# A change to a kernel

A Trainium2 kernel in raw Bass for eight cores. Each change is traced through the code before it is run; then its result is given, and at the end why.

## The inputs

From the reference program:

~~~python
kernel_name = 'mk_recurrent_d1_jaxref_1024_c9a68d'
def setup_inputs(seed: int = 0):
    np.random.seed(seed)
    _w = jnp.asarray
    def _L0_attn_setup():
        import jax, jax.numpy as jnp
        import numpy as np
        B, L, E, H, G, W, D = (2, 4096, 1024, 16, 2, 256, 64)
        def _rope(q, k, sin, cos):
            qe, qo = (q[..., ::2], q[..., 1::2])
            ke, ko = (k[..., ::2], k[..., 1::2])
            q_rot = jnp.concatenate([qe * cos - qo * sin, qe * sin + qo * cos], axis=-1)
            k_rot = jnp.concatenate([ke * cos - ko * sin, ke * sin + ko * cos], axis=-1)
            return (q_rot, k_rot)
        key = jax.random.key(seed)
        ks = jax.random.split(key, 8)
        kv_dim = E // (H // G)
        s = 0.02
        return {'x': jax.random.normal(ks[0], (B, L, E), jnp.float32), 'Wq1': jax.random.normal(ks[1], (E, E), jnp.float32) * s, 'Wq2': jax.random.normal(ks[2], (E, E), jnp.float32) * s, 'Wk1': jax.random.normal(ks[3], (E, kv_dim), jnp.float32) * s, 'Wk2': jax.random.normal(ks[4], (E, kv_dim), jnp.float32) * s, 'Wv': jax.random.normal(ks[5], (E, kv_dim), jnp.float32) * s, 'Wout': jax.random.normal(ks[6], (E, E), jnp.float32) * s, 'bout': jnp.zeros((E,), jnp.float32), 'lq1': jnp.full((D,), 0.1, jnp.float32), 'lk1': jnp.full((D,), 0.1, jnp.float32), 'lq2': jnp.full((D,), -0.1, jnp.float32), 'lk2': jnp.full((D,), -0.1, jnp.float32)}
    _L0_attn_in = _L0_attn_setup()
    def _L0_ffn_setup():
        import jax, jax.numpy as jnp
        import numpy as np
        DIM = 1024
        HIDDEN = 3072
        SCALE = 1.0 / 127.0
        def _dequant(w_int, dtype):
            return w_int.astype(dtype) * jnp.asarray(SCALE, dtype)
        key = jax.random.key(seed)
        k_x, k_g, k_u, k_d = jax.random.split(key, 4)
        x = jax.random.normal(k_x, (4, 2048, DIM), dtype=jnp.float32)
        w_gate = jax.random.randint(k_g, (HIDDEN, DIM), -127, 128, dtype=jnp.int32)
        w_up = jax.random.randint(k_u, (HIDDEN, DIM), -127, 128, dtype=jnp.int32)
        w_down = jax.random.randint(k_d, (DIM, HIDDEN), -127, 128, dtype=jnp.int32)
        return {'x': x, 'w_gate': w_gate, 'w_up': w_up, 'w_down': w_down}
    _L0_ffn_in = _L0_ffn_setup()
    _d = {
        "L0_attn_x": _L0_attn_in["x"],
        "L0_attn_Wq1": _L0_attn_in["Wq1"],
        "L0_attn_Wq2": _L0_attn_in["Wq2"],
        "L0_attn_Wk1": _L0_attn_in["Wk1"],
        "L0_attn_Wk2": _L0_attn_in["Wk2"],
        "L0_attn_Wv": _L0_attn_in["Wv"],
        "L0_attn_Wout": _L0_attn_in["Wout"],
        "L0_attn_bout": _L0_attn_in["bout"],
        "L0_attn_lq1": _L0_attn_in["lq1"],
        "L0_attn_lk1": _L0_attn_in["lk1"],
        "L0_attn_lq2": _L0_attn_in["lq2"],
        "L0_attn_lk2": _L0_attn_in["lk2"],
        "L0_ffn_w_gate": _L0_ffn_in["w_gate"],
        "L0_ffn_w_up": _L0_ffn_in["w_up"],
        "L0_ffn_w_down": _L0_ffn_in["w_down"],
    }
    _x0 = _d["L0_attn_x"]
    _d["L0_attn_x"] = jax.random.normal(jax.random.fold_in(jax.random.key(seed), 1), (2, 16384, 1024), dtype=_x0.dtype)
    del _x0
    return _d
~~~

## The kernel

This version passes the check below. Parts that the changes do not touch are left out, as marked.

~~~python
import numpy as np
from contextlib import ExitStack
import concourse.bass as bass
import concourse.mybir as mybir
from concourse.bass_utils import run_bass_kernel_spmd
F32 = mybir.dt.float32
BF16 = mybir.dt.bfloat16
I32 = mybir.dt.int32
AF = mybir.ActivationFunctionType
ALU = mybir.AluOpType
AX = mybir.AxisListType
B, L, E, H, G, W, D = 2, 16384, 1024, 16, 2, 256, 64
HID = 3072
# ... lines 14 to 16 left out
AW = 2176
ACH = AW // 128
TGRP = 512
NGRP = QPC // TGRP
EPS = 1e-5
# ... lines 22 to 32 stand in the diff
NT = 2 * NW
# ... lines 34 to 51 left out
    t, half = divmod(j, 2)
# ... lines 53 to 63 left out
def build_nc():
# ... lines 65 to 70 left out
    wq_f = ap("wq_f", [NPS * 128, 2048], F32, "ExternalInput")
    wout = ap("wout", [E, E], F32, "ExternalInput")
    bout = ap("bout", [1, E], F32, "ExternalInput")
    lvec = ap("lvec", [1, 256], F32, "ExternalInput")
    wgu_i = ap("wgu_i", [24 * 128, 2048], I32, "ExternalInput")
    wd_i = ap("wd_i", [HID, E], I32, "ExternalInput")
    tcos = ap("tcos", [128, AW], F32, "ExternalInput")
    tsin = ap("tsin", [128, AW], F32, "ExternalInput")
    iden = ap("iden", [128, 128], F32, "ExternalInput")
    out = ap("out", [QPC, E], F32, "ExternalOutput")
    scr_gu = ap("scr_gu", [24 * 128, 2048], BF16, "Internal")
    scr_b = ap("scr_b", [3, E], BF16, "Internal")
    scr_q = ap("scr_q", [ACH, 128, 2, 1024], BF16, "Internal")
    with ExitStack() as ctx:
        sb = lambda n, s, d: ctx.enter_context(nc.sbuf_tensor(n, s, d))
        mksem = lambda n: ctx.enter_context(nc.semaphore(n))
        ident_sb = sb("ident_sb", [128, 128], BF16)
        zbias = sb("zbias", [128, 1], F32)
        epsb = sb("epsb", [128, 1], F32)
# ... lines 90 to 108 stand in the diff
        s_lb = mksem("s_lb")
        s_le = mksem("s_le")
        s_lc = mksem("s_lc")
        s_bo = mksem("s_bo")
# ... lines 113 to 119 stand in the diff
        s_amv = mksem("s_amv")
# ... lines 121 to 125 left out
        s_axv = mksem("s_axv")
        s_pj = mksem("s_pj")
        s_r1 = mksem("s_r1")
        s_r2 = mksem("s_r2")
        s_q1 = mksem("s_q1")
# ... lines 131 to 153 stand in the diff
            rstd = sb1("rstd", [128, NCK], F32)
            abias = sb1("abias", [128, NCK], F32)
            lv_sb = sb1("lv_sb", [1, 256], F32)
            dots = sb1("dots", [1, 130], F32)
            bo_sb = sb1("bo_sb", [128, 8], F32)
            bsp = [sb1(f"bsp{i}", [128, 8], BF16) for i in range(3)]
# ... lines 160 to 165 left out
            def chunk_src(i):
                if i < ACH:
# ... lines 168 to 191 stand in the diff
                    e.dma_start(out=ident_sb[:], in_=iden).then_inc(s_iden, 16)
                    def rsqrt(i):
                        e.wait_ge(s_amv, i + 1)
                        e.tensor_tensor(ve[:, i:i + 1], mvb[:, i, 1:2], epsb[:], ALU.add).then_inc(s_ave, 1)
                        e.wait_ge(s_ave, i + 1)
# ... lines 197 to 203 stand in the diff
                    e.wait_ge(s_bs, 1)
                    e.tensor_tensor(brem[0][:], bo_sb[:], bsp[0][:], ALU.subtract).then_inc(s_bs, 1)
                    e.wait_ge(s_bs, 2)
                    e.tensor_copy(bsp[1][:], brem[0][:]).then_inc(s_bs, 1)
                    e.wait_ge(s_bs, 3)
# ... lines 209 to 233 stand in the diff
                        if i >= 4:
                            e.wait_ge(s_axe, i - 3)
                        e.dma_start(out=xa_f32[i % 4][:], in_=chunk_src(i)).then_inc(s_xa[i % 4], 16)
# ... lines 237 to 251 stand in the diff
                            for i in range(4):
# ... lines 253 to 312 stand in the diff
                        e.wait_ge(s_axe, i + 1)
                        if i >= 2:
                            e.wait_ge(s_axv, i - 1)
                        for k in range(8):
                            ins = e.transpose(ps_x[i % 2][:, k, :], xa_tm[i % 2][:, k * 128:(k + 1) * 128],
                                              ident_sb[:])
                            if k == 7:
                                ins.then_inc(s_axt, 1)
# ... lines 321 to 327 stand in the diff
                        for half, ps in ((0, ps_e), (1, ps_o)):
                            for k in range(8):
                                w = wk_sb[:, k, half * 128:half * 128 + 128] if p == 0 else \
                                    wq_sb[:, p - 1, k, half * 128:half * 128 + 128]
                                ins = e.matmul(ps[pp % 2][:, 0:tn], w, xna_fm[tb % 2][:, k, 0:tn],
                                               start=(k == 0), stop=(k == 7))
                                if half == 1 and k == 7:
# ... lines 335 to 341 stand in the diff
                        for j in range(nj):
                            for k in range(8):
                                ins = e.matmul(ps_v[:, j * 128:(j + 1) * 128],
                                               xna_fm[tb % 2][:, k, j * 128:(j + 1) * 128], wv_sb[:, k, :],
                                               start=(k == 0), stop=(k == 7))
# ... lines 347 to 362 stand in the diff
                                     start=True, stop=True).then_inc(s_lb, 1)
                @blk.vector
                def _(e):
                    def stats(i):
                        buf = xa_f32[i % 4]
                        e.wait_ge(s_xa[i % 4], 16 * (i // 4 + 1))
                        e.bn_stats(bnb[:, i % 2, 0:6], buf[:, 0:512])
                        e.bn_stats(bnb[:, i % 2, 6:12], buf[:, 512:1024]).then_inc(s_ast, 1)
                        e.wait_ge(s_ast, i + 1)
                        e.bn_aggr(mvb[:, i, :], bnb[:, i % 2, :]).then_inc(s_amv, 1)
                    def shift(i):
                        e.wait_ge(s_ars, i + 1)
                        e.scalar_tensor_tensor(abias[:, i:i + 1], mvb[:, i, 0:1], -1.0, rstd[:, i:i + 1],
                                               ALU.mult, ALU.mult).then_inc(s_abi, 1)
                    def rope(tb, p):
# ... lines 378 to 388 stand in the diff
                        if pp >= 1:
                            e.wait_ge(s_q2, pp)
                        e.tensor_tensor(rt[2][:, 0:tn], pe, sn, ALU.mult)
                        e.tensor_tensor(rt[3][:, 0:tn], po, cs, ALU.mult).then_inc(s_r2, 1)
                    e.memset(zbias[:], 0.0)
                    e.memset(epsb[:], EPS)
                    e.memset(mhalf[:], -0.5)
# ... lines 396 to 421 stand in the diff
                            e.wait_ge(s_lc, 1)
                            e.tensor_scalar(lamt[:, 5:6], lamt[:, 4:5], 0.8, None, ALU.add).then_inc(s_lc, 1)
# ... lines 424 to 427 left out
                            for i in range(4):
                                ins = e.tensor_scalar(lamc[:, 2 * i + 1:2 * i + 2], lamt[:, 6:7], -1.0, None,
                                                      ALU.mult)
                                if i == 3:
                                    ins.then_inc(s_lamc, 1)
                @blk.scalar
                def _(e):
                    def normalise(i):
                        e.wait_ge(s_xa[i % 4], 16 * (i // 4 + 1))
                        e.wait_ge(s_abi, i + 1)
                        if i >= 2:
                            e.wait_ge(s_axt, i - 1)
                        e.activation(xa_tm[i % 2][:], xa_f32[i % 4][:], AF.Identity,
                                     bias=abias[:, i:i + 1], scale=rstd[:, i:i + 1]).then_inc(s_axe, 1)
                    def evict_x(i):
                        e.wait_ge(s_axt, i + 1)
                        e.activation(chunk_dst(i), ps_x[i % 2][:], AF.Identity,
                                     bias=zbias[:], scale=1.0).then_inc(s_axv, 1)
                    def convert(t):
                        e.wait_ge(s_ci[t % 3], 16 * (t // 3 + 1))
                        src = cin[t % 3][:]
# ... lines 449 to 502 stand in the diff
        s_st = mksem("s_st")
# ... lines 504 to 515 left out
        s_s = mksem("s_s")
# ... lines 517 to 529 left out
        with ExitStack() as c2:
            sb2 = lambda n, s, d: c2.enter_context(nc.sbuf_tensor(n, s, d))
# ... lines 532 to 538 stand in the diff
            mvb2 = sb2("mvb2", [128, 2], F32)
            ve2 = sb2("ve2", [128, 1], F32)
            rstd2 = sb2("rstd2", [128, 1], F32)
            abias2 = sb2("abias2", [128, 1], F32)
            tnh = [sb2(f"tnh{i}", [128, TGRP], F32) for i in range(2)]
# ... lines 544 to 550 stand in the diff
            rl = sb2("rl", [128, 4, 8], F32)
            p_sb = [sb2(f"p_sb{i}", [128, 2, 2, 256], BF16) for i in range(4)]
# ... lines 553 to 564 left out
                return (dd // 8) * 56 + 48 + dd % 8
# ... lines 566 to 577 stand in the diff
                        e.wait_ge(s_ve, c + 1)
                        if c >= 1:
                            e.wait_ge(s_xe, c)
# ... lines 581 to 586 stand in the diff
                        i = 4 * (u % 2)
                        p4 = p_sb[u % 4][:].rearrange("p h b k -> p (h b) k")
                        e.tensor_tensor(p4, p4, rl[:, (u // 2) % 4, i:i + 4].unsqueeze(2).to_broadcast([128, 4, 256]),
                                        ALU.mult).then_inc(s_sc, 1)
                    def add_x(j):
                        t, half = divmod(j, 2)
                        e.wait_ge(s_pr, j + 1)
                        e.wait_ge(s_xw[t % 3], 16 * (t // 3 + 1))
                        w = xw[t % 3][:, half * 512:(half + 1) * 512]
# ... lines 596 to 601 stand in the diff
                            signs((s - 2) // 2)
                            scale(s - 2)
# ... lines 604 to 607 left out
                def _(e):
                    def load_tile(i):
# ... lines 610 to 622 stand in the diff
                        e.dma_start(out=xw[t % 3][:],
                                    in_=x_ffn[t * 128:(t + 1) * 128, :]).then_inc(s_xw[t % 3], 16)
                    def store(t):
# ... lines 626 to 637 stand in the diff
                        if s % 16 == 10 and 2 <= (s + 22) // 16 < ACH:
                            load_q((s + 22) // 16)
# ... lines 640 to 651 left out
                def _(e):
                    def scores(u):
# ... lines 654 to 661 stand in the diff
                            for h in range(2):
# ... lines 663 to 667 left out
                                if p == 1 and h == 1:
                                    ins.then_inc(s_s, 1)
# ... lines 670 to 680 left out
                    def gate(i):
# ... lines 682 to 684 left out
                        e.wait_ge(s_w[i % 3], 16 * (i // 3 + 1))
# ... lines 686 to 699 left out
                    def down(dd, part):
                        grp, r = divmod(dd, 8)
                        tt, half = divmod(r, 2)
# ... lines 703 to 709 stand in the diff
# ... lines 710 to 718 left out
                    def transposes(u):
                        v = u // 2
                        e.wait_ge(s_A, u + 1)
                        if u % 2 == 0 and v >= 1:
                            e.wait_ge(s_Te, v)
                        for h in range(2):
                            for kb in range(2):
                                ins = e.transpose(ps_t[:, kb, h, u % 2, :],
                                                  d_sb[u % 4][:, h, kb * 128:(kb + 1) * 128], ident_sb[:])
                                if h == 1 and kb == 1:
                                    ins.then_inc(s_T, 1)
# ... lines 730 to 734 left out
                    def values(qd):
                        n = qd // 4
                        e.wait_ge(s_Te, 2 * qd + 2)
                        for kb in range(2):
                            for g in range(2):
                                ins = e.matmul(ps_m[64 * g:64 * g + 64, :],
                                               v_tm[:, n + kb, 64 * g:64 * g + 64],
                                               dT_sb[qd % 2][:, kb, g, :, :].rearrange("p a b -> p (a b)"),
                                               start=(kb == 0), stop=(kb == 1))
                                if kb == 1 and g == 1:
                                    ins.then_inc(s_av, 1)
                    def project_out(j):
                        t, half = divmod(j, 2)
# ... lines 748 to 753 stand in the diff
                            ins = e.matmul(ps_m[:], a_sb[t % 3][:, k, :],
                                           wout_sb[:, k, half * 512:(half + 1) * 512],
# ... lines 756 to 789 left out
                def _(e):
                    def maxima(u):
                        e.wait_ge(s_s, u + 1)
                        for h in range(2):
                            e.tensor_reduce(negm[:, u % 4, 2 * h:2 * h + 2], ps_s[(2 * u + h) % 3][:],
                                            AX.X, ALU.max, negate=True).then_inc(s_mx, 1)
# ... lines 796 to 800 left out
                    def combine(u):
# ... lines 802 to 804 left out
                        e.tensor_tensor(d_sb[u % 4][:], p_sb[u % 4][:, :, 0, :], p_sb[u % 4][:, :, 1, :],
                                        ALU.add).then_inc(s_A, 1)
# ... lines 807 to 814 left out
                    def gate_out(j):
# ... lines 816 to 819 left out
                        e.scalar_tensor_tensor(g, ps_m[:], C_DOWN, g, ALU.mult, ALU.mult).then_inc(s_pr, 1)
                    def evict_x(c):
                        e.wait_ge(s_xt, c + 1)
                        e.tensor_copy(xn_fm[(c // 4 + 1) % 2][:, :, (c % 4) * 128:(c % 4 + 1) * 128],
                                      ps_mx).then_inc(s_xv, 1)
                    def gate_in(s):
                        e.wait_ge(s_th, s + 1)
                        if is_m(s):
# ... lines 828 to 830 left out
                            e.scalar_tensor_tensor(u_sb[i % 2][:], tnh[s % 2][:], 1.0, ps_f[gate_use(i) % 3][:],
                                                   ALU.add, ALU.mult).then_inc(s_u, 1)
                        else:
# ... lines 834 to 837 left out
                            e.scalar_tensor_tensor(g_sb[t % 3][:, half * 512:(half + 1) * 512], tnh[s % 2][:], 1.0,
                                                   ps_f[down_use(dd) % 3][:], ALU.add, ALU.mult).then_inc(s_u, 1)
# ... lines 840 to 844 left out
                    def stats(c):
                        e.wait_ge(s_x, 16 * (c + 1))
                        e.bn_stats(bnb2[:, 0:6], xc[:, 0:512])
                        e.bn_stats(bnb2[:, 6:12], xc[:, 512:1024]).then_inc(s_st, 1)
# ... lines 849 to 940 left out
    wq_f = np.concatenate([_k_major(w, even(range(4 * s, 4 * s + 4)) + odd(range(4 * s, 4 * s + 4)))
                           for w in (wq1, wq2) for s in range(4)], axis=0)
# ... lines 943 to 973 left out
~~~

## The check

Each version is built for the chip and then run in the instruction-level simulator with its race detector on. The run must end, and the outputs must be finite and agree with the reference within bounds. A version can fail by a data race, a semaphore race, a deadlock, NaN or inf, wrong values, a read of memory that it has not written, or a refusal by the build. The simulator fills memory that was never written with NaN and refuses most reads of bytes that still belong to an earlier tile.

## Change 1, to the kernel above

~~~diff
--- before.py
+++ after.py
@@ -22,11 +22,24 @@
 INV127 = 1.0 / 127.0
 C_GATE = 0.5 * INV127
 C_DOWN = 0.25 * INV127 ** 3
-TB = [(0, 512), (512, 512), (1024, 512), (1536, 512), (2048, 128)]
+TB = [(0, 128), (128, 512), (640, 512), (1152, 512), (1664, 512)]
 NTB = len(TB)
 NCK = ACH + 4
 NPS = 8
-NCV = 2 + NPS + 24
+NPP = 9 * NTB
+NG1 = 20
+NCV = 2 + NPS + NG1
+WV_T = 1 + NPS
+def chunk_slot(i):
+    return 9 * ((i - 1) // 4) + 2 * ((i - 1) % 4) + 1
+def conv_slot(t):
+    return t - 1 if t <= WV_T else 9 + (9 * (t - WV_T - 1)) // 5
+STATS_AT = {chunk_slot(i) - 5: i for i in range(1, NCK) if chunk_slot(i) >= 5}
+SHIFT_AT = {p + 1: i for p, i in STATS_AT.items()}
+XT_AT = {chunk_slot(i): i for i in range(1, NCK)}
+LOADX_AT = {chunk_slot(i) - 9: i for i in range(1, NCK) if chunk_slot(i) >= 9}
+CONV_AT = {conv_slot(t): t for t in range(1, NCV)}
+assert len(CONV_AT) == NCV - 1 and max(CONV_AT) < NPP
 SPG = 32
 NST = SPG * NGRP
 NU = NST
@@ -90,19 +103,22 @@
         mhalf = sb("mhalf", [128, 1], F32)
         ones1 = sb("ones1", [1, 128], F32)
         ones3 = sb("ones3", [3, 128], BF16)
-        bias3 = sb("bias3", [3, E], BF16)
         lamt = sb("lamt", [128, 8], F32)
         lamc = sb("lamc", [128, 8], F32)
         k_sb = [sb(f"k_sb{i}", [128, AW], BF16) for i in range(2)]
         v_tm = sb("v_tm", [128, ACH, 128], BF16)
-        xn_fm = [sb(f"xn_fm{i}", [128, 8, TGRP], BF16) for i in range(2)]
+        xn_fm = [sb("xn_fm0", [128, 8, TGRP], BF16)]
+        wgut = [sb(f"wgut{i}", [128, 16, 128], BF16) for i in range(2)]
+        q_sb = [sb(f"q_sb{i}", [128, 2, 2, 4, 128], BF16) for i in range(2)]
         s_const = mksem("s_const")
         s_iden = mksem("s_iden")
         s_lamc = mksem("s_lamc")
         s_kc = mksem("s_kc")
         s_b3 = mksem("s_b3")
-        s_cs = [mksem(f"s_cs{i}") for i in range(2)]
-        s_qs = mksem("s_qs")
+        s_cs = [mksem(f"s_cs{i}") for i in range(3)]
+        s_qs = [mksem(f"s_qs{i}") for i in range(NTB)]
+        s_w = [mksem(f"s_w{i}") for i in range(3)]
+        s_qb = [mksem(f"s_qb{i}") for i in range(2)]
         s_lv = mksem("s_lv")
         s_lm = mksem("s_lm")
         s_lr = mksem("s_lr")
@@ -113,7 +129,7 @@
         s_bs = mksem("s_bs")
         s_bw = mksem("s_bw")
         s_xa = [mksem(f"s_xa{i}") for i in range(4)]
-        s_tab = [mksem(f"s_tab{i}") for i in range(2)]
+        s_tab = [mksem(f"s_tab{i}") for i in range(NTB)]
         s_ci = [mksem(f"s_ci{i}") for i in range(3)]
         s_cvt = mksem("s_cvt")
         s_ast = mksem("s_ast")
@@ -131,23 +147,22 @@
         s_q2 = mksem("s_q2")
         s_pv = mksem("s_pv")
         s_vv = mksem("s_vv")
-        NPP = NTB * 9
         with ExitStack() as c1:
             sb1 = lambda n, s, d: c1.enter_context(nc.sbuf_tensor(n, s, d))
             ps1 = lambda n, s, d: c1.enter_context(nc.psum_tensor(n, s, d))
+            rst = [[sb1(f"rst{i}{h}", [128, 4, NPS, 128], BF16) for h in range(2)] for i in range(2)]
+            kst = [sb1(f"kst{h}", [128, AW], BF16) for h in range(2)]
             wk_sb = sb1("wk_sb", [128, 8, 256], BF16)
             wv_sb = sb1("wv_sb", [128, 8, 128], BF16)
             wq_sb = sb1("wq_sb", [128, NPS, 8, 256], BF16)
-            cos_sb = sb1("cos_sb", [128, AW], F32)
-            sin_sb = sb1("sin_sb", [128, AW], F32)
+            cos_sb = [sb1(f"cos_sb{i}", [128, 512], F32) for i in range(2)]
+            sin_sb = [sb1(f"sin_sb{i}", [128, 512], F32) for i in range(2)]
             xa_f32 = [sb1(f"xa_f32_{i}", [128, E], F32) for i in range(4)]
             xa_tm = [sb1(f"xa_tm{i}", [128, E], BF16) for i in range(2)]
             xna_fm = [sb1(f"xna_fm{i}", [128, 8, 512], BF16) for i in range(2)]
             cin = [sb1(f"cin{i}", [128, 2048], I32) for i in range(3)]
-            cout = [sb1(f"cout{i}", [128, 2048], BF16) for i in range(2)]
+            cout = [sb1(f"cout{i}", [128, 2048], BF16) for i in range(3)]
             rt = [sb1(f"rt{i}", [128, 512], F32) for i in range(4)]
-            rst = [[sb1(f"rst{i}{h}", [128, 4, NPS, 128], BF16) for h in range(2)] for i in range(2)]
-            kst = [sb1(f"kst{h}", [128, AW], BF16) for h in range(2)]
             bnb = sb1("bnb", [128, 2, 12], F32)
             mvb = sb1("mvb", [128, NCK, 2], F32)
             ve = sb1("ve", [128, NCK], F32)
@@ -168,24 +183,20 @@
                     return x_attn[i * 128:(i + 1) * 128, :]
                 return x_ffn[(i - ACH) * 128:(i - ACH + 1) * 128, :]
             def chunk_dst(i):
+                j = (i - 1) % 4
+                if i == 0:
+                    return xna_fm[0][:, :, 0:128]
                 if i < ACH:
-                    return xna_fm[(i // 4) % 2][:, :, (i % 4) * 128:(i % 4 + 1) * 128]
-                return xn_fm[0][:, :, (i - ACH) * 128:(i - ACH + 1) * 128]
-            def chunks_of(tb):
-                return range(4 + 4 * tb, min(8 + 4 * tb, NCK))
+                    return xna_fm[((i - 1) // 4 + 1) % 2][:, :, j * 128:j * 128 + 128]
+                return xn_fm[0][:, :, j * 128:j * 128 + 128]
             def conv_src(t):
                 if t == 0:
                     return wk_f[:, :].bitcast(I32)
-                if t == 1:
+                if t < WV_T:
+                    return wq_f[(t - 1) * 128:t * 128, :].bitcast(I32)
+                if t == WV_T:
                     return wv_f[:, :].bitcast(I32)
-                if t < 2 + NPS:
-                    return wq_f[(t - 2) * 128:(t - 1) * 128, :].bitcast(I32)
-                return wgu_i[(t - 2 - NPS) * 128:(t - 1 - NPS) * 128, :]
-            def tiles_of(tb, p):
-                lo = {1: 0, 2: 8, 3: 16}.get(tb)
-                if lo is None or p < 1:
-                    return []
-                return [2 + NPS + lo + p - 1]
+                return wgu_i[(t - 10) * 128:(t - 9) * 128, :]
             with nc.Block("proj") as blk:
                 @blk.gpsimd
                 def _(e):
@@ -197,7 +208,7 @@
                         e.tensor_tensor(rstd[:, i:i + 1], ve[:, i:i + 1], mhalf[:],
                                         ALU.pow).then_inc(s_ars, 1)
                     e.wait_ge(s_const, 1)
-                    for i in range(4):
+                    for i in range(3):
                         rsqrt(i)
                     e.wait_ge(s_bo, 16)
                     e.tensor_copy(bsp[0][:], bo_sb[:]).then_inc(s_bs, 1)
@@ -209,25 +220,24 @@
                     e.tensor_tensor(brem[1][:], brem[0][:], bsp[1][:], ALU.subtract).then_inc(s_bs, 1)
                     e.wait_ge(s_bs, 4)
                     e.tensor_copy(bsp[2][:], brem[1][:]).then_inc(s_bs, 1)
-                    for tb, (t0, tn) in enumerate(TB):
-                        for p in range(9):
-                            pp = 9 * tb + p
-                            if p >= 1 and p % 2 == 0 and 4 + 4 * tb + p // 2 - 1 in chunks_of(tb):
-                                rsqrt(4 + 4 * tb + p // 2 - 1)
-                            if p == 0:
-                                d1, d2 = kst[0][:, t0:t0 + tn], kst[1][:, t0:t0 + tn]
-                                s1, s2 = rt, rt
-                                cut = lambda a: a[:, 0:tn]
-                            else:
-                                d1 = rst[tb % 2][0][:, 0:tn // 128, p - 1, :]
-                                d2 = rst[tb % 2][1][:, 0:tn // 128, p - 1, :]
-                                cut = lambda a: a[:, 0:tn].rearrange("p (j t) -> p j t", t=128)
-                                if p == 1 and tb >= 2:
-                                    e.wait_ge(s_qs, 16 * 8 * (tb - 1))
-                            e.wait_ge(s_r1, pp + 1)
-                            e.tensor_tensor(d1, cut(rt[0]), cut(rt[1]), ALU.subtract).then_inc(s_q1, 1)
-                            e.wait_ge(s_r2, pp + 1)
-                            e.tensor_tensor(d2, cut(rt[2]), cut(rt[3]), ALU.add).then_inc(s_q2, 1)
+                    for pp in range(NPP):
+                        tb, p = divmod(pp, 9)
+                        t0, tn = TB[tb]
+                        if pp in STATS_AT:
+                            rsqrt(STATS_AT[pp])
+                        if p == 0:
+                            d1, d2 = kst[0][:, t0:t0 + tn], kst[1][:, t0:t0 + tn]
+                            cut = lambda a: a[:, 0:tn]
+                        else:
+                            d1 = rst[tb % 2][0][:, 0:tn // 128, p - 1, :]
+                            d2 = rst[tb % 2][1][:, 0:tn // 128, p - 1, :]
+                            cut = lambda a: a[:, 0:tn].rearrange("p (j t) -> p j t", t=128)
+                            if p == 1 and tb >= 2:
+                                e.wait_ge(s_qs[tb - 2], 16 * 8)
+                        e.wait_ge(s_r1, pp + 1)
+                        e.tensor_tensor(d1, cut(rt[0]), cut(rt[1]), ALU.subtract).then_inc(s_q1, 1)
+                        e.wait_ge(s_r2, pp + 1)
+                        e.tensor_tensor(d2, cut(rt[2]), cut(rt[3]), ALU.add).then_inc(s_q2, 1)
                 @blk.sync
                 def _(e):
                     def load_x(i):
@@ -237,15 +247,21 @@
                     def load_w(t):
                         if t >= 3:
                             e.wait_ge(s_cvt, t - 2)
-                        n = 1024 if t == 1 else 2048
+                        n = 1024 if t == WV_T else 2048
                         e.dma_start(out=cin[t % 3][:, 0:n], in_=conv_src(t)).then_inc(s_ci[t % 3], 16)
                     def store_w(t):
-                        m = t - 2 - NPS
+                        m = t - WV_T - 1
                         e.wait_ge(s_cvt, t + 1)
                         e.dma_start(out=scr_gu[m * 128:(m + 1) * 128, :],
-                                    in_=cout[m % 2][:]).then_inc(s_cs[m % 2], 16)
+                                    in_=cout[m % 3][:]).then_inc(s_cs[m % 3], 16)
+                    def load_tab(tb):
+                        t0, tn = TB[tb]
+                        if tb >= 2:
+                            e.wait_ge(s_r2, 9 * (tb - 1))
+                        e.dma_start(out=cos_sb[tb % 2][:, 0:tn], in_=tcos[:, t0:t0 + tn]).then_inc(s_tab[tb], 16)
+                        e.dma_start(out=sin_sb[tb % 2][:, 0:tn], in_=tsin[:, t0:t0 + tn]).then_inc(s_tab[tb], 16)
                     def store_q(tb):
-                        n = TB[tb][1] // 128
+                        b0, n = TB[tb][0] // 128, TB[tb][1] // 128
                         e.wait_ge(s_q1, 9 * tb + 9)
                         e.wait_ge(s_q2, 9 * tb + 9)
                         for half in range(2):
@@ -253,60 +269,58 @@
                                 ii, hh = divmod(i, 2)
                                 r0 = hh * 64 + half * 32
                                 e.dma_start(
-                                    out=scr_q[4 * tb:4 * tb + n, r0:r0 + 32, ii, :].rearrange("j r x -> r j x"),
+                                    out=scr_q[b0:b0 + n, r0:r0 + 32, ii, :].rearrange("j r x -> r j x"),
                                     in_=rst[tb % 2][half][32 * i:32 * i + 32, 0:n].rearrange(
-                                        "r j a t -> r j (a t)")).then_inc(s_qs, 16)
+                                        "r j a t -> r j (a t)")).then_inc(s_qs[tb], 16)
+                    load_x(0)
+                    load_w(0)
+                    load_tab(0)
+                    load_x(1)
+                    load_w(1)
+                    load_x(2)
+                    load_w(2)
                     e.dma_start(out=lv_sb[:], in_=lvec).then_inc(s_lv, 16)
-                    load_x(0)
-                    load_x(1)
-                    load_w(0)
-                    load_x(2)
-                    load_w(1)
+                    e.dma_start(out=bo_sb[:], in_=bout.rearrange("o (p n) -> (o p) n", p=128)).then_inc(s_bo, 16)
                     load_x(3)
-                    load_w(2)
-                    e.dma_start(out=cos_sb[:, 0:512], in_=tcos[:, 0:512]).then_inc(s_tab[0], 16)
-                    e.dma_start(out=sin_sb[:, 0:512], in_=tsin[:, 0:512]).then_inc(s_tab[0], 16)
-                    e.dma_start(out=bo_sb[:], in_=bout.rearrange("o (p n) -> (o p) n", p=128)).then_inc(s_bo, 16)
                     load_w(3)
-                    load_w(4)
-                    load_w(5)
-                    e.dma_start(out=cos_sb[:, 512:AW], in_=tcos[:, 512:AW]).then_inc(s_tab[1], 16)
-                    e.dma_start(out=sin_sb[:, 512:AW], in_=tsin[:, 512:AW]).then_inc(s_tab[1], 16)
-                    for tb in range(NTB):
-                        for p in range(9):
-                            if p % 2 == 0 and p < 8 and 4 + 4 * tb + p // 2 in chunks_of(tb):
-                                load_x(4 + 4 * tb + p // 2)
-                            if tb == 0 and p + 6 < 2 + NPS:
-                                load_w(p + 6)
-                            if tb == 0 and p >= 6:
-                                load_w(2 + NPS + p - 6)
-                            for t in tiles_of(tb, p):
-                                if t + 3 < NCV:
-                                    load_w(t + 3)
+                    for pp in range(NPP):
+                        if pp in CONV_AT:
+                            t = CONV_AT[pp]
+                            if t + 3 < NCV:
+                                load_w(t + 3)
+                            if t > WV_T:
                                 store_w(t)
-                            if p == 3 and tb >= 1:
-                                store_q(tb - 1)
-                            if p == 3 and tb == NTB - 1:
-                                e.wait_ge(s_bs, 5)
-                                for i in range(3):
-                                    e.dma_start(out=scr_b[i].rearrange("(p n) -> p n", p=128),
-                                                in_=bsp[i][:]).then_inc(s_bw, 16)
-                                e.wait_ge(s_q1, 9 * tb + 1)
-                                e.wait_ge(s_q2, 9 * tb + 1)
-                                for half in range(2):
-                                    for i in range(4):
-                                        br, g = divmod(i, 2)
-                                        r0 = g * 64 + half * 32
-                                        e.dma_start(out=k_sb[br][r0:r0 + 32, :],
-                                                    in_=kst[half][32 * i:32 * i + 32, :]).then_inc(s_kc, 16)
+                        if pp in LOADX_AT:
+                            load_x(LOADX_AT[pp])
+                        if pp % 9 == 3 and pp // 9 + 1 < NTB:
+                            load_tab(pp // 9 + 1)
+                        if pp == 7:
+                            e.wait_ge(s_bs, 5)
+                            for i in range(3):
+                                e.dma_start(out=scr_b[i].rearrange("(p n) -> p n", p=128),
+                                            in_=bsp[i][:]).then_inc(s_bw, 16)
+                        if pp % 9 == 4 and pp >= 9:
+                            store_q(pp // 9 - 1)
+                        if pp == 9 * (NTB - 1) + 5:
+                            e.wait_ge(s_q1, 9 * (NTB - 1) + 1)
+                            e.wait_ge(s_q2, 9 * (NTB - 1) + 1)
+                            for half in range(2):
+                                for i in range(4):
+                                    br, g = divmod(i, 2)
+                                    r0 = g * 64 + half * 32
+                                    e.dma_start(out=k_sb[br][r0:r0 + 32, :],
+                                                in_=kst[half][32 * i:32 * i + 32, :]).then_inc(s_kc, 16)
+                            for i in range(2):
+                                e.wait_ge(s_cs[i], 16)
+                                e.dma_start(out=wgut[i][:].rearrange("p k n -> p (k n)"),
+                                            in_=scr_gu[i * 128:(i + 1) * 128, :]).then_inc(s_w[i], 16)
+                            for b in range(2):
+                                e.wait_ge(s_qs[b], 16 * 8)
+                                e.dma_start(out=q_sb[b][:].rearrange("p i b s t -> p i (b s t)"),
+                                            in_=scr_q[b]).then_inc(s_qb[b], 16)
                     store_q(NTB - 1)
-                    e.wait_ge(s_bw, 16 * 3)
-                    e.dma_start(out=bias3[:], in_=scr_b).then_inc(s_b3, 16)
-                    e.wait_ge(s_qs, 16 * 8 * NTB)
-                    e.wait_ge(s_kc, 16 * 8)
-                    e.wait_ge(s_b3, 16)
-                    e.wait_ge(s_cs[0], 16 * 12)
-                    e.wait_ge(s_cs[1], 16 * 12)
+                    for i in range(3):
+                        e.wait_ge(s_cs[i], 16 * ((NG1 - 1 - i) // 3 + 1))
                 @blk.tensor
                 def _(e):
                     def transposes(i):
@@ -321,7 +335,8 @@
                     def pair(tb, p):
                         pp = 9 * tb + p
                         tn = TB[tb][1]
-                        e.wait_ge(s_cvt, 1 if p == 0 else p + 2)
+                        if tb == 0:
+                            e.wait_ge(s_cvt, p + 1)
                         if pp >= 2:
                             e.wait_ge(s_r1, pp - 1)
                             e.wait_ge(s_r2, pp - 1)
@@ -335,7 +350,7 @@
                                     ins.then_inc(s_pj, 1)
                     def values(tb):
                         if tb == 0:
-                            e.wait_ge(s_cvt, 2)
+                            e.wait_ge(s_cvt, WV_T + 1)
                         else:
                             e.wait_ge(s_vv, tb)
                         nj = TB[tb][1] // 128
@@ -347,16 +362,14 @@
                                 if j == nj - 1 and k == 7:
                                     ins.then_inc(s_pv, 1)
                     e.wait_ge(s_iden, 16)
-                    for i in range(4):
-                        transposes(i)
+                    transposes(0)
                     for tb in range(NTB):
-                        e.wait_ge(s_axv, min(4 * tb + 4, ACH))
+                        e.wait_ge(s_axv, 4 * tb + 1)
                         for p in range(9):
                             pair(tb, p)
-                            if p == 0:
-                                values(tb)
-                            if p >= 2 and p % 2 == 0 and 4 + 4 * tb + p // 2 - 1 in chunks_of(tb):
-                                transposes(4 + 4 * tb + p // 2 - 1)
+                            if 9 * tb + p in XT_AT:
+                                transposes(XT_AT[9 * tb + p])
+                        values(tb)
                         if tb == 0:
                             e.wait_ge(s_lr, 1)
                             e.matmul(ps_lam[:], ones1[:], dots[:, 128:130],
@@ -378,11 +391,11 @@
                         pp = 9 * tb + p
                         t0, tn = TB[tb]
                         e.wait_ge(s_pj, pp + 1)
-                        if p == 0 and tb < 2:
+                        if p == 0:
                             e.wait_ge(s_tab[tb], 16 * 2)
                         if pp >= 1:
                             e.wait_ge(s_q1, pp)
-                        cs, sn = cos_sb[:, t0:t0 + tn], sin_sb[:, t0:t0 + tn]
+                        cs, sn = cos_sb[tb % 2][:, 0:tn], sin_sb[tb % 2][:, 0:tn]
                         pe, po = ps_e[pp % 2][:, 0:tn], ps_o[pp % 2][:, 0:tn]
                         e.tensor_tensor(rt[0][:, 0:tn], pe, cs, ALU.mult)
                         e.tensor_tensor(rt[1][:, 0:tn], po, sn, ALU.mult).then_inc(s_r1, 1)
@@ -396,26 +409,25 @@
                     e.memset(ones3[:], 1.0)
                     e.memset(lamc[:], 1.0)
                     e.memset(ones1[:], 1.0).then_inc(s_const, 1)
-                    for i in range(4):
+                    for i in range(3):
                         stats(i)
-                        if i >= 1:
-                            shift(i - 1)
-                    shift(3)
-                    e.wait_ge(s_lv, 16)
-                    e.tensor_tensor(dots[:, 0:64], lv_sb[:, 0:64], lv_sb[:, 64:128], ALU.mult)
-                    e.tensor_tensor(dots[:, 64:128], lv_sb[:, 128:192], lv_sb[:, 192:256],
-                                    ALU.mult).then_inc(s_lm, 1)
-                    e.wait_ge(s_lm, 1)
-                    e.tensor_reduce(dots[:, 128:129], dots[:, 0:64], AX.X, ALU.add)
-                    e.tensor_reduce(dots[:, 129:130], dots[:, 64:128], AX.X, ALU.add).then_inc(s_lr, 1)
-                    for tb in range(NTB):
-                        for p in range(9):
-                            if p % 2 == 1 and 4 + 4 * tb + p // 2 in chunks_of(tb):
-                                stats(4 + 4 * tb + p // 2)
-                            rope(tb, p)
-                            if p >= 1 and p % 2 == 0 and 4 + 4 * tb + p // 2 - 1 in chunks_of(tb):
-                                shift(4 + 4 * tb + p // 2 - 1)
-                        if tb == 1:
+                        shift(i)
+                    for pp in range(NPP):
+                        tb, p = divmod(pp, 9)
+                        if pp in STATS_AT:
+                            stats(STATS_AT[pp])
+                        if pp in SHIFT_AT:
+                            shift(SHIFT_AT[pp])
+                        rope(tb, p)
+                        if pp == 2:
+                            e.wait_ge(s_lv, 16)
+                            e.tensor_tensor(dots[:, 0:64], lv_sb[:, 0:64], lv_sb[:, 64:128], ALU.mult)
+                            e.tensor_tensor(dots[:, 64:128], lv_sb[:, 128:192], lv_sb[:, 192:256],
+                                            ALU.mult).then_inc(s_lm, 1)
+                            e.wait_ge(s_lm, 1)
+                            e.tensor_reduce(dots[:, 128:129], dots[:, 0:64], AX.X, ALU.add)
+                            e.tensor_reduce(dots[:, 129:130], dots[:, 64:128], AX.X, ALU.add).then_inc(s_lr, 1)
+                        if pp == 18:
                             e.wait_ge(s_le, 1)
                             e.tensor_tensor(lamt[:, 4:5], lamt[:, 2:3], lamt[:, 3:4],
                                             ALU.subtract).then_inc(s_lc, 1)
@@ -449,54 +461,47 @@
                         if t == 0:
                             e.activation(wk_sb[:].rearrange("p k n -> p (k n)"), src.bitcast(F32), AF.Identity,
                                          bias=zbias[:], scale=0.125).then_inc(s_cvt, 1)
-                        elif t == 1:
+                        elif t < WV_T:
+                            e.activation(wq_sb[:, t - 1].rearrange("p k n -> p (k n)"), src.bitcast(F32),
+                                         AF.Identity, bias=zbias[:], scale=1.0).then_inc(s_cvt, 1)
+                        elif t == WV_T:
                             e.activation(wv_sb[:].rearrange("p k n -> p (k n)"), src.bitcast(F32)[:, 0:1024],
                                          AF.Identity, bias=zbias[:], scale=1.0).then_inc(s_cvt, 1)
-                        elif t < 2 + NPS:
-                            e.activation(wq_sb[:, t - 2].rearrange("p k n -> p (k n)"), src.bitcast(F32),
-                                         AF.Identity, bias=zbias[:], scale=1.0).then_inc(s_cvt, 1)
                         else:
-                            m = t - 2 - NPS
-                            if m >= 2:
-                                e.wait_ge(s_cs[m % 2], 16 * (m // 2))
-                            e.activation(cout[m % 2][:], src, AF.Identity,
+                            m = t - WV_T - 1
+                            if m >= 3:
+                                e.wait_ge(s_cs[m % 3], 16 * (m // 3))
+                            e.activation(cout[m % 3][:], src, AF.Identity,
                                          bias=zbias[:], scale=1.0).then_inc(s_cvt, 1)
                     def evict_v(tb):
-                        n = TB[tb][1] // 128
+                        b0, n = TB[tb][0] // 128, TB[tb][1] // 128
                         e.wait_ge(s_pv, tb + 1)
-                        e.activation(v_tm[:, 4 * tb:4 * tb + n, :].rearrange("p j d -> p (j d)"),
+                        e.activation(v_tm[:, b0:b0 + n, :].rearrange("p j d -> p (j d)"),
                                      ps_v[:, 0:n * 128], AF.Identity, bias=zbias[:], scale=1.0).then_inc(s_vv, 1)
                     e.wait_ge(s_const, 1)
-                    for i in range(4):
+                    normalise(0)
+                    evict_x(0)
+                    convert(0)
+                    for i in (1, 2):
                         normalise(i)
-                        if i >= 1:
-                            evict_x(i - 1)
-                        if i >= 2:
-                            convert(i - 2)
-                    evict_x(3)
-                    convert(2)
-                    for tb in range(NTB):
-                        for p in range(9):
-                            if tb == 0 and p < 7:
-                                convert(3 + p)
-                            if p == 1:
-                                evict_v(tb)
-                            if p >= 3 and p % 2 == 1 and 4 + 4 * tb + p // 2 - 1 in chunks_of(tb):
-                                evict_x(4 + 4 * tb + p // 2 - 1)
-                            for t in tiles_of(tb, p):
-                                convert(t)
-                            if p >= 1 and p % 2 == 0 and 4 + 4 * tb + p // 2 - 1 in chunks_of(tb):
-                                normalise(4 + 4 * tb + p // 2 - 1)
-                        if 4 + 4 * tb + 3 in chunks_of(tb):
-                            evict_x(4 + 4 * tb + 3)
-                        if tb == 0:
+                    for pp in range(NPP):
+                        tb, p = divmod(pp, 9)
+                        if pp in CONV_AT:
+                            convert(CONV_AT[pp])
+                        if pp in SHIFT_AT:
+                            normalise(SHIFT_AT[pp])
+                        if pp - 1 in XT_AT:
+                            evict_x(XT_AT[pp - 1])
+                        if p == 1 and tb >= 1:
+                            evict_v(tb - 1)
+                        if pp == 11:
                             e.wait_ge(s_lb, 1)
                             e.activation(lamt[:, 2:4], ps_lam[:], AF.Exp,
                                          bias=zbias[:], scale=1.0).then_inc(s_le, 1)
+                    evict_v(NTB - 1)
         s_wd = mksem("s_wd")
+        s_cv = [mksem(f"s_cv{i}") for i in range(24 - NG1)]
         s_wo = mksem("s_wo")
-        s_w = [mksem(f"s_w{i}") for i in range(3)]
-        s_q = [mksem(f"s_qb{i}") for i in range(2)]
         s_x = mksem("s_x")
         s_xw = [mksem(f"s_xw{i}") for i in range(3)]
         s_out = [mksem(f"s_out{i}") for i in range(3)]
@@ -532,7 +537,9 @@
             ps2 = lambda n, s, d: c2.enter_context(nc.psum_tensor(n, s, d))
             wdT = sb2("wdT", [128, 24, E], BF16)
             wout_sb = sb2("wout_sb", [128, 8, E], BF16)
-            wgut = [sb2(f"wgut{i}", [128, 16, 128], BF16) for i in range(3)]
+            xn_fm.append(sb2("xn_fm1", [128, 8, TGRP], BF16))
+            wgut.append(sb2("wgut2", [128, 16, 128], BF16))
+            bias3 = sb2("bias3", [3, E], BF16)
             xc = sb2("xc", [128, E], F32)
             xn_tm = sb2("xn_tm", [128, E], BF16)
             bnb2 = sb2("bnb2", [128, 12], F32)
@@ -544,7 +551,6 @@
             u_sb = [sb2(f"u_sb{i}", [128, TGRP], BF16) for i in range(2)]
             h_sb = sb2("h_sb", [128, 24, TGRP], BF16)
             g_sb = [sb2(f"g_sb{i}", [128, E], F32) for i in range(3)]
-            q_sb = [sb2(f"q_sb{i}", [128, 2, 2, 4, 128], BF16) for i in range(2)]
             negm = sb2("negm", [128, 4, 4], F32)
             zs = sb2("zs", [128, 4, 8], F32)
             rz = sb2("rz", [128, 4, 8], F32)
@@ -566,12 +572,8 @@
             with nc.Block("main") as blk:
                 @blk.gpsimd
                 def _(e):
-                    for i in range(4):
-                        e.dma_start(out=wdT[:, 6 * i:6 * i + 6, :],
-                                    in_=wd_i[768 * i:768 * i + 768, :].rearrange("(k p) n -> p k n", p=128)
-                                    ).then_inc(s_wd, 16)
-                    e.dma_start(out=wout_sb[:],
-                                in_=wout.rearrange("(k p) n -> p k n", p=128)).then_inc(s_wo, 16)
+                    e.wait_ge(s_qs[NTB - 1], 16 * 8)
+                    e.wait_ge(s_kc, 16 * 8)
                     def rsqrt(c):
                         e.wait_ge(s_mv, c + 1)
                         e.tensor_tensor(ve2[:], mvb2[:, 1:2], epsb[:], ALU.add).then_inc(s_ve, 1)
@@ -581,6 +583,8 @@
                         e.tensor_tensor(rstd2[:], ve2[:], mhalf[:], ALU.pow).then_inc(s_rd, 1)
                     def signs(v):
                         e.wait_ge(s_rz, v + 1)
+                        if v == 0:
+                            e.wait_ge(s_lamc, 1)
                         e.tensor_tensor(rl[:, v % 4, :], rz[:, v % 4, :], lamc[:], ALU.mult).then_inc(s_rl, 1)
                     def scale(u):
                         e.wait_ge(s_rl, u // 2 + 1)
@@ -596,6 +600,15 @@
                         e.tensor_tensor(w, w, g_sb[t % 3][:, half * 512:(half + 1) * 512],
                                         ALU.add).then_inc(s_os, 1)
                     for s in range(NEND):
+                        if s < 2 * (24 - NG1) and s % 2 == 0:
+                            m = NG1 + s // 2
+                            e.dma_start(out=scr_gu[m * 128:(m + 1) * 128, :],
+                                        in_=wgu_i[m * 128:(m + 1) * 128, :]).then_inc(s_cv[m - NG1], 16)
+                        if s < 24:
+                            e.dma_start(out=wdT[:, s, :], in_=wd_i[128 * s:128 * s + 128, :]).then_inc(s_wd, 16)
+                        if s == 24:
+                            e.dma_start(out=wout_sb[:],
+                                        in_=wout.rearrange("(k p) n -> p k n", p=128)).then_inc(s_wo, 16)
                         if s - 3 in LN_AT:
                             rsqrt(LN_AT[s - 3])
                         if s % 2 == 0 and 2 <= s < NU + 2:
@@ -610,13 +623,14 @@
                         if i >= 3:
                             e.wait_ge(s_up, i - 2)
                         m = i % 24
+                        if i < 24 and m >= NG1:
+                            e.wait_ge(s_cv[m - NG1], 16)
                         e.dma_start(out=wgut[i % 3][:].rearrange("p k n -> p (k n)"),
                                     in_=scr_gu[m * 128:(m + 1) * 128, :]).then_inc(s_w[i % 3], 16)
                     def load_q(b):
-                        if b >= 2:
-                            e.wait_ge(s_s, 16 * (b - 2) + 8)
+                        e.wait_ge(s_s, 16 * (b - 2) + 8)
                         e.dma_start(out=q_sb[b % 2][:].rearrange("p i b s t -> p i (b s t)"),
-                                    in_=scr_q[b]).then_inc(s_q[b % 2], 16)
+                                    in_=scr_q[b]).then_inc(s_qb[b % 2], 16)
                     def load_xw(t):
                         if t >= 3:
                             e.wait_ge(s_out[t % 3], 16 * (t // 3))
@@ -626,12 +640,12 @@
                         e.wait_ge(s_os, 2 * t + 2)
                         e.dma_start(out=out[t * 128:(t + 1) * 128, :],
                                     in_=xw[t % 3][:]).then_inc(s_out[t % 3], 16)
-                    load_tile(0)
-                    load_q(0)
-                    load_q(1)
-                    load_tile(1)
+                    for tb in range(NTB):
+                        e.wait_ge(s_qs[tb], 16 * 8)
                     for t in range(3):
                         load_xw(t)
+                    e.wait_ge(s_bw, 16 * 3)
+                    e.dma_start(out=bias3[:], in_=scr_b).then_inc(s_b3, 16)
                     for s in range(NEND):
                         if is_m(s) and m_index(s) + 2 < 24 * NGRP:
                             load_tile(m_index(s) + 2)
@@ -654,8 +668,10 @@
                         t, c = divmod(u, 8)
                         n, qt = divmod(t, 2)
                         b = n + qt
+                        if u == 0:
+                            e.wait_ge(s_kc, 16 * 8)
                         if c == 0 and (t == 0 or qt == 1):
-                            e.wait_ge(s_q[b % 2], 16 * (b // 2 + 1))
+                            e.wait_ge(s_qb[b % 2], 16 * (b // 2 + 1))
                         if u >= 1:
                             e.wait_ge(s_p, 2 * u - 1)
                         for p in range(2):
@@ -703,7 +719,7 @@
                         if part == 0:
                             bank_free(down_use(dd))
                             if dd == 0:
-                                e.wait_ge(s_wd, 16 * 4)
+                                e.wait_ge(s_wd, 16 * 24)
                             if r == 0:
                                 e.wait_ge(s_h, 24 * grp + 12)
                         elif r == 0:
@@ -748,6 +764,7 @@
                         e.wait_ge(s_ae, 2 * t + 2)
                         if j == 0:
                             e.wait_ge(s_wo, 16)
+                            e.wait_ge(s_b3, 16)
                         e.matmul(ps_m[:], ones3[:], bias3[:, half * 512:(half + 1) * 512],
                                  start=True, stop=False)
                         for k in range(8):
~~~

### Trace

1. Hunks in order.
- `TB` is reordered to 128 tokens, then 4×512. New slot tables `STATS_AT`, `SHIFT_AT`, `XT_AT`, `LOADX_AT`, `CONV_AT`; `NCV` = 30, `NPP` = 45.
- Outer SBUF: `bias3` leaves, `xn_fm` keeps one tile, two `wgut` and two `q_sb` come in. `s_cs` becomes 3, `s_qs` 5, `s_tab` 5; `s_w` and `s_qb` move out.
- c1: `rst` and `kst` go first; cos/sin become two 512-wide halves; `cout` becomes 3.
- `chunk_dst` and `conv_src` are renumbered.
- GpSimd, sync, tensor, vector and scalar programs of `proj` are driven by `pp`.
- Sync of `proj` prefetches `wgut` and `q_sb`; trailing waits move into `main`.
- Main: `xn_fm1`, `wgut2`, `bias3` are allocated in c2. GpSimd casts weight tiles 20..23 by DMA and loads `wdT` in 24 pieces. Waits on `s_kc`, `s_b3`, `s_lamc`, `s_cv` are added.

2. Slot tables by hand. `chunk_slot`: 1→1, 2→3, 3→5, 4→7, 5→10, 6→12, 7→14, 8→16, 9→19, …, 16→34, 17→37, 20→43. `XT_AT` covers 1..20, and `transposes(0)` stands before the loop. `STATS_AT` takes slots of at least 5, so {0:3, 2:4, 5:5, 7:6, 9:7, …, 38:20}; `for i in range(3)` covers 0, 1, 2. Stats are complete. `SHIFT_AT` is {1:3, 3:4, 6:5, …}, complete likewise. `CONV_AT`: t=1..9 at 0..8, then 9, 10, 12, 14, 16, …, t=29 at 43; 29 distinct keys, so the assert holds.

3. `LOADX_AT = {chunk_slot(i) - 9: i ... if chunk_slot(i) >= 9}` gives {1:5, 3:6, 5:7, 7:8, 10:9, …, 34:20}. Chunks 1 to 4 have slots 1, 3, 5, 7, all below 9, so the prologue must load 0 to 4. Does it? Its calls are `load_x(0)`, `load_x(1)`, `load_x(2)`, and `load_x(3)` before `load_w(3)`. The next line is `for pp in range(NPP):`, whose only x load is `load_x(LOADX_AT[pp])`. The removed program reached chunk 4 through `load_x(4 + 4 * tb + p // 2)` at tb=0, p=0; nothing replaces it. The sync block's lines are all printed, either in the hunks or as lines 234–236 and 252, so no omitted line of that queue can hold the call. Chunk 4 is never loaded.

4. Who needs chunk 4? Vector at pp=2 runs `stats(4)`, which does `e.wait_ge(s_xa[i % 4], 16 * (i // 4 + 1))`: `s_xa[0]` ≥ 32. Increments to `s_xa[0]` come from chunks 0, 4, 8, … Chunk 0 gives 16. Could chunk 8 supply the second 16, making stale data rather than a hang? `load_x(8)` sits at pp=7 behind `e.wait_ge(s_axe, i - 3)`, that is 5. `s_axe` reaches 5 only after `normalise(4)`, which itself waits for `s_xa[0]` ≥ 32 and `s_abi` ≥ 5. The circle is closed.

5. The stop in detail. Scalar before the loop does normalise 0, evict 0, convert 0, normalise 1 and 2. `normalise(2)` wants `s_axt` ≥ 1, met by `transposes(0)`. Scalar pp=0: convert(1). pp=1: convert(2), `normalise(3)`. pp=2: convert(3), `evict_x(1)`. pp=3: convert(4), then `normalise(4)` blocks. Sync pp=3 issues `load_w(7)`, needing `s_cvt` ≥ 5, which is met, then `load_x(6)` with `s_axe` ≥ 3, then `load_tab(1)`. At pp=4 `load_w(8)` needs `s_cvt` ≥ 6, from convert(5), which stands behind the blocked `normalise(4)`. Sync does not even reach pp=7. Vector halts before `rope(0, 2)`, so `s_r1` stays at 2; GpSimd stops at `rsqrt(4)`, and tensor's `pair(0, 4)` wants `s_r1` ≥ 3. All five queues stand still.

6. Does something fail before that? Space first, since the proj sum looks tight. c1 big tiles: rst 32768, kst 8704, wk 4096, wv 2048, wq 32768, cos/sin 8192, xa_f32 16384, xa_tm 4096, xna 16384, cin 24576, cout 12288, rt 8192, together 170496. Outer big tiles: k_sb 8704, v_tm 4352, xn_fm0 8192, wgut 8192, q_sb 8192, together 37632. Sum 208128.

7. Small tiles: outer 256+4+4+4+512+256+32+32 = 1100; c1 96+168+84+84+84+1024+520+32+48 = 2140, and `brem`, whose line is left out, two of about 32 each. Total about 211432 against about 208 KiB (by the Trainium skill's SBUF page). About 1.4 KB remains, more than a few 32-byte roundings use. The growth over the old version is 1024 bytes. No refusal for space is seen.

8. Races in the short prefix before the stop. `pair(0, p)` waits `s_cvt` ≥ p+1: p=0 needs tile 0, p=1 needs tile 1, which is `wq_sb[0]`; the numbering agrees with `conv_src`. `rope(0, 0)` waits `s_tab[0]` ≥ 32 with exactly two DMAs on it, so the full count means both landed, as the skill's DMA page requires. Chunk 0 goes to `xna_fm[0]`, chunk 1 to `xna_fm[1]`; tb=0 reads only 0. `load_w(3)` reuses `cin[0]` after `s_cvt` ≥ 1. `load_x(5)` waits `s_axe` ≥ 2, which is after `normalise(1)`; `stats(1)` also precedes that normalise through `s_abi`. `ps_x[i % 2]` reuse is held by `s_axv`: `transposes(2)` waits for 1. No unordered pair appears.

9. Later places, briefly. `load_tab(2)` waits `s_r2` ≥ 9, the end of block 0's reads. `store_q(0)` maps block 0 to `scr_q` row 0, and block 1 has b0=1, consistent with `TB`. `wgut[i]` prefetch waits `s_cs[i]` ≥ 16 for m=0 and 1; the next store on each semaphore follows convert m+3, which waited for that 16. `main`'s GpSimd waits `s_qs[4]` and `s_kc` before `wdT` overlays `rst` and `kst`. DMA casts of int32 to bf16 are issued from GpSimd, the engine the skill's DMA page requires. These close, but none is reached.

10. Weighing. One fault is certain on every schedule: no `load_x(4)`, with `stats(4)` waiting for `s_xa[0]` = 32 while only 16 can come. Nothing printed produces an earlier refusal or race. The forecast is a hang in the `proj` block, with vector standing at `stats(4)` and scalar at `normalise(4)`.

Verdict before the run: it deadlocks (chance of passing: 2 in 100).

### Result

The version deadlocked.

~~~text
DeadlockException: Deadlock detected!
simulate(): machine quiescent with 5 timeline(s) still parked — deadlock:
  Core 0: ACT waits for SP, SP waits for ACT.
  Core 0: ACT is stuck at I-2244 (EventSemaphore, just before kernel.py:452): s_xa0 (Sem127) is 16 and must be >= 32. SP I-364 (DMACopy, kernel.py:246) would add 16, but comes 11 instructions after I-353, where SP is stuck; 3 more instructions would add to it.
  Core 0: SP is stuck at I-353 (EventSemaphore, just before kernel.py:251): s_cvt (Sem139) is 5 and must be >= 6. ACT I-2249 (Activation, kernel.py:465) would add 1, but comes 5 instructions after I-2244, where ACT is stuck; 24 more instructions would add to it.
  Core 0: DVE is stuck at I-1772 (EventSemaphore, just before kernel.py:382): s_xa0 (Sem127) is 16 and must be >= 32. SP I-364 (DMACopy, kernel.py:246) would add 16, but comes 11 instructions after I-353, where SP is stuck; 3 more instructions would add to it.
  Core 0: PL is stuck at I-81 (EventSemaphore, just before kernel.py:206): s_amv (Sem141) is 4 and must be >= 5. DVE I-1776 (BNStatsAggregate, kernel.py:385) would add 1, but comes 4 instructions after I-1772, where DVE is stuck; 16 more instructions would add to it.
  Core 0: PE is stuck at I-654 (EventSemaphore, just before kernel.py:347): s_r1 (Sem149) is 2 and must be >= 3. DVE I-1780 (TensorTensor, kernel.py:401) would add 1, but comes 8 instructions after I-1772, where DVE is stuck; 42 more instructions would add to it.
~~~

## Trying a fix

Step 3 found it: no `load_x(4)`. ACT and DVE wait on `s_xa0`, 16 of 32, for SP's I-364, `load_x(8)`; SP stops earlier, at `s_cvt` 5 of 6. The prologue must load chunk 4, which has no slot in `LOADX_AT`; after `load_w(3)`, `s_axe` is already 1.

~~~diff
--- before.py
+++ after.py
@@ -284,4 +284,5 @@
                     load_x(3)
                     load_w(3)
+                    load_x(4)
                     for pp in range(NPP):
                         if pp in CONV_AT:
~~~

`load_w(3)` waits for `convert(0)`, which follows `normalise(0)`, so `load_x(4)` finds `s_axe` at 1 and reuses `xa_f32[0]` safely. `stats(4)` then gets its count of 32, and `load_x(8)` stays behind `normalise(4)`. No space is added. The later slots close when walked through by hand. What remains open is the main block, where the slots of `project_out` and the overlays of small tiles rest on lines left out. A pass is likely. Chance of passing: 85 in 100.

The patched version passed the check.

The run confirms that the added `load_x(4)` ends the deadlock and that the outputs agree with the reference. The patched version was not run on a chip. It cures the fault: chunk 4's data and its count now come from its own load. `LOADX_AT` holds chunks 5 to 20, so no other load is missing. The forecast's doubt about `main` rested on left-out lines.

## Why change 1 failed

The deciding rule comes from the code: a wait needs an increment that does not depend on it. Before the change the prologue loaded the first four chunks, and one test, `in chunks_of(tb)`, chose the rest in the sync, vector and scalar programs alike, so the loads covered the same chunks as their consumers.

A chip would hang too (not run): the waits cannot be satisfied there either.

The trace in hindsight. The forecast of a deadlock was right. Steps 3 to 5 decided it and hold: they named the missing load and the places where all five queues stop.

The space total in steps 6 and 7 recounts to 211432 bytes, with `brem` assumed from a left-out line; the build went through.

Step 9 is incomplete: it closes the `wdT` overlay with `s_qs[4]` and `s_kc`, but `rst[1]` is read by `store_q(3)` on `s_qs[3]`, for which GpSimd does not wait. What orders it is the ring: `store_q(4)` issues DMAs of the same shapes later on the same queue, so on the same rings, and within one ring a later packet's write comes after an earlier packet's read. The patched version leaves those lines as they are and passed; the failing run stopped before `main`.

To carry over. When a software-pipelined load schedule is rebuilt from a slot table with a lookahead filter, list the indices issued by the prologue and by the table together, and check that every index the consumers wait for appears exactly once.
